# Start-up load order and first weight selection, last-batch store in pieces, and the place of one bx-split step on the Vector engine

A Trainium2 kernel in raw Bass, reviewed for correctness before it was run.

## The reference

~~~python
import numpy as np
import jax
import jax.numpy as jnp
def _softmax(x, axis=-1):
    return jax.nn.softmax(x, axis=axis)
def _gelu(x):
    return jax.nn.gelu(x, approximate=True)
def _silu(x):
    return jax.nn.silu(x)
def _sigmoid(x):
    return jax.nn.sigmoid(x)
def _layernorm(x, axis=-1, eps=1e-05):
    m = jnp.mean(x, axis=axis, keepdims=True)
    v = jnp.var(x, axis=axis, keepdims=True)
    return (x - m) / jnp.sqrt(v + eps)
def _scatter_add(tgt, idx, src, axis=0):
    return tgt.at[idx].add(src)
def _segment_sum(src, seg, n):
    return jax.ops.segment_sum(src, seg, n)
kernel_name = 'mk_cond_resid_d2_seqx_r2_be1dff'
def setup_inputs(seed: int=0):
    np.random.seed(seed)
    _w = jnp.asarray
    def _rec_inputs():
        import jax
        import jax.numpy as jnp
        _rk = jax.random.key(seed)
        x = -7.109e-05 + 0.9999 * jax.random.normal(jax.random.fold_in(_rk, 1), (64, 128, 2048), jnp.float32)
        _lenS = 128 - jax.random.randint(jax.random.fold_in(_rk, 7), (64,), 0, max(1, 128 // 4) + 1, jnp.int32)
        _lenS2 = 128 - jax.random.randint(jax.random.fold_in(_rk, 8), (64,), 0, max(1, 128 // 4) + 1, jnp.int32)
        itok_B_0_15 = jax.random.randint(jax.random.fold_in(_rk, 11), (64,), 0, 16, jnp.int32)
        itok_B_4_50 = jax.random.randint(jax.random.fold_in(_rk, 12), (64,), 4, 51, jnp.int32)
        return (x, itok_B_0_15, itok_B_4_50)
    x, itok_B_0_15, itok_B_4_50 = _rec_inputs()
    def _L0_cond_setup():
        import jax, jax.numpy as jnp
        import numpy as np
        B, C, T = (64, 128, 2048)
        S, D = (16, 128)
        key = jax.random.key(seed)
        k1, k2, k3 = jax.random.split(key, 3)
        x = jax.random.normal(k1, (B, C, T), dtype=jnp.float32)
        condition = jax.random.randint(k2, (B,), 0, S, dtype=jnp.int64)
        bound = float(np.sqrt(6.0 / C))
        weights = jax.random.uniform(k3, (S, C, D), dtype=jnp.float32, minval=-bound, maxval=bound)
        return {'x': x, 'condition': condition, 'weights': weights}
    _L0_cond_all = _L0_cond_setup()
    _L0_cond_in = {k: v for k, v in _L0_cond_all.items() if k in ('weights',)}
    del _L0_cond_all
    def _L1_cond_setup():
        import jax, jax.numpy as jnp
        import numpy as np
        RANK = 16
        ALPHA = 16.0
        SCALING = ALPHA / RANK
        key = jax.random.key(seed)
        k1, k2, k3, k4 = jax.random.split(key, 4)
        batch, n_tok, d_in, d_out, n_adapters, rank = (8, 1024, 2048, 2048, 64, RANK)
        x = jax.random.normal(k1, (batch, n_tok, d_in), dtype=jnp.float32)
        A = jax.random.normal(k2, (n_adapters, d_out, rank), dtype=jnp.float32) * 0.02
        B = jax.random.normal(k3, (n_adapters, rank, d_in), dtype=jnp.float32)
        adapter_ids = jax.random.randint(k4, (batch,), 0, n_adapters, dtype=jnp.int32)
        return {'x': x, 'A': A, 'B': B, 'adapter_ids': adapter_ids}
    _L1_cond_all = _L1_cond_setup()
    _L1_cond_in = {k: v for k, v in _L1_cond_all.items() if k in ('A', 'B')}
    del _L1_cond_all
    return {'x': x, 'itok_B_0_15': itok_B_0_15, 'itok_B_4_50': itok_B_4_50, 'L0_cond_weights': _L0_cond_in['weights'], 'L1_cond_A': _L1_cond_in['A'], 'L1_cond_B': _L1_cond_in['B']}
def reference(x, itok_B_0_15, itok_B_4_50, L0_cond_weights, L1_cond_A, L1_cond_B):
    import jax
    import jax.numpy as jnp
    def _L0_cond_ref(x, condition, weights):
        import jax, jax.numpy as jnp
        import numpy as np
        B, C, T = (64, 128, 2048)
        S, D = (16, 128)
        W = weights[condition]
        return jnp.einsum('bct,bcd->bdt', x, W)
    def _L1_cond_ref(x, A, B, adapter_ids):
        import jax, jax.numpy as jnp
        import numpy as np
        RANK = 16
        ALPHA = 16.0
        SCALING = ALPHA / RANK
        B_req = B[adapter_ids]
        A_req = A[adapter_ids]
        Bx = jnp.einsum('bni,bri->bnr', x, B_req)
        out = jnp.einsum('bnr,bor->bno', Bx, A_req)
        return out * SCALING
    x = x + _L0_cond_ref(x, itok_B_0_15, L0_cond_weights)
    x = x + _L1_cond_ref(x, L1_cond_A, L1_cond_B, itok_B_4_50)
    return x
_drawn_inputs = setup_inputs
def setup_inputs(seed=0):
    import zlib
    import numpy as np
    out = dict(_drawn_inputs(seed))
    spreads = {}
    factors = {}
    for name, (base, spread) in spreads.items():
        noise = np.random.default_rng([zlib.crc32(name.encode()), seed]).standard_normal(out[name].shape)
        drawn = base * np.exp(spread * noise) if base else spread * noise
        out[name] = jnp.asarray(drawn.astype(out[name].dtype))
    for name, factor in factors.items():
        out[name] = (out[name] * factor).astype(out[name].dtype)
    return out
~~~

## The kernel before

This version passed the check below.

~~~python
from contextlib import ExitStack
import concourse.bass as bass
from concourse import mybir
F32 = mybir.dt.float32
BF16 = mybir.dt.bfloat16
I32 = mybir.dt.int32
ALU = mybir.AluOpType
ACT = mybir.ActivationFunctionType
AX = mybir.AxisListType
P = 128
GROUPS = 4
SLOTS = 4
BX_PARTS = 3
UPDATE_LAG = 3
KSLOTS = 8
NPART = KSLOTS + BX_PARTS
def build(nc, x, cond, adapter, w, ab, out):
    BATCHES, C, T = x.shape
    EXPERTS = w.shape[1]
    ADAPTERS = ab.shape[0]
    CHUNKS = T // P
    R = ab.shape[2] // (2 * CHUNKS)
    CPG = CHUNKS // GROUPS
    GW = CPG * P
    BLOCKS = BATCHES // SLOTS
    assert C == P and KSLOTS * R == P and GW * 4 == 2048 and BATCHES % SLOTS == 0
    with ExitStack() as ctx:
        def sb(name, shape, dt):
            return ctx.enter_context(nc.sbuf_tensor(name, shape, dt))
        def psum(name, shape, dt):
            return ctx.enter_context(nc.psum_tensor(name, shape, dt))
        def sem(name):
            return ctx.enter_context(nc.semaphore(name))
        ids_cond = sb("ids_cond", [1, BATCHES], I32)
        ids_adapter = sb("ids_adapter", [1, BATCHES], I32)
        w_table = sb("w_table", [P, EXPERTS * C], F32)
        ident_f32 = sb("ident_f32", [P, P], F32)
        ident_bf16 = sb("ident_bf16", [P, P], BF16)
        x_sb = [sb(f"x_sb{s}", [P, T], F32) for s in range(SLOTS)]
        ab_sb = [sb(f"ab_sb{s}", [P, 2, CHUNKS, R], F32) for s in range(SLOTS)]
        y_sb = [sb(f"y_sb{s}", [P, T], F32) for s in range(SLOTS)]
        z_sb = [sb(f"z_sb{s}", [P, T], F32) for s in range(SLOTS)]
        w_sel = [sb(f"w_sel{s}", [P, C], F32) for s in range(2)]
        y_rem = [sb(f"y_rem{s}", [P, T], F32) for s in range(2)]
        y_part3 = [sb(f"y_part3{s}", [P, T], BF16) for s in range(2)]
        ab_parts = [sb(f"ab_parts{s}", [P, CHUNKS, NPART, R], BF16) for s in range(SLOTS)]
        ab_rem = sb("ab_rem", [P, 2, CHUNKS, R], F32)
        at_sb = [sb(f"at_sb{s}", [P, T], BF16) for s in range(2)]
        bx = sb("bx", [P, R], F32)
        bx_rem = sb("bx_rem", [P, R], F32)
        bx_parts = sb("bx_parts", [P, KSLOTS, R], BF16)
        bxt_sb = [sb(f"bxt_sb{s}", [P, P], BF16) for s in range(2)]
        y_ps = [psum(f"y_ps{s}", [P, GW], F32) for s in range(2)]
        z_ps = [psum(f"z_ps{s}", [P, GW], F32) for s in range(2)]
        at_ps = [psum(f"at_ps{s}", [P, 2 * GW], BF16) for s in range(2)]
        bx_ps = [psum(f"bx_ps{s}", [P, 512], F32) for s in range(2)]
        tables_loaded = sem("tables_loaded")
        ids_loaded = sem("ids_loaded")
        x_loaded = [sem(f"x_loaded{s}") for s in range(SLOTS)]
        ab_loaded = [sem(f"ab_loaded{s}") for s in range(SLOTS)]
        z_stored = [sem(f"z_stored{s}") for s in range(SLOTS)]
        zeroed = sem("zeroed")
        ident_ready = sem("ident_ready")
        w_ready = sem("w_ready")
        y_summed = sem("y_summed")
        y_copied = sem("y_copied")
        y_rem_ready = sem("y_rem_ready")
        y_part3_ready = sem("y_part3_ready")
        ab_part1 = sem("ab_part1")
        ab_rem_ready = sem("ab_rem_ready")
        ab_part2 = sem("ab_part2")
        ab_part3 = sem("ab_part3")
        a_slots_full = sem("a_slots_full")
        at_turned = sem("at_turned")
        at_copied = sem("at_copied")
        bx_summed = sem("bx_summed")
        bx_split = sem("bx_split")
        bxt_turned = sem("bxt_turned")
        bxt_copied = sem("bxt_copied")
        z_summed = sem("z_summed")
        z_ready = sem("z_ready")
        BX_OPS = 5
        def live(k):
            return not isinstance(k, int) or 0 <= k < BATCHES
        def wait(eng, semaphore, value):
            if not isinstance(value, int) or value > 0:
                eng.wait_ge(semaphore, value)
        def turn(q, u, lag):
            return q - 1 if u < lag else q
        def lagged(k, q, u, g, lag):
            if g >= lag:
                return k, q, u, g - lag
            return k - 1, turn(q, u, 1), (u - 1) % SLOTS, g - lag + GROUPS
        def steps(eng, step, first_block, end_block, last):
            for k in range(SLOTS * first_block):
                step(k, k // SLOTS, k % SLOTS)
            with eng.Fori(first_block, end_block) as q:
                for u in range(SLOTS):
                    step(q * SLOTS + u, q, u)
            for k in range(SLOTS * end_block, last + 1):
                step(k, k // SLOTS, k % SLOTS)
        LAST = BATCHES + 2
        block = ctx.enter_context(nc.Block())
        @block.sync
        def _(sp):
            def load(b, s):
                sp.dma_start(x_sb[s][:, :], x[bass.ds(b, 1)].rearrange("o c t -> (o c) t")).then_inc(x_loaded[s], 16)
                a = sp.value_load(ids_adapter[0:1, bass.ds(b, 1)], min_val=0, max_val=ADAPTERS - 1)
                sp.dma_start(ab_sb[s][:, :, :, :].rearrange("p m j r -> p (m j r)"),
                             ab[bass.ds(a, 1)].rearrange("o p f -> (o p) f")).then_inc(ab_loaded[s], 16)
            sp.dma_start(ids_adapter[:, :], adapter).then_inc(ids_loaded, 16)
            sp.dma_start(ids_cond[:, :], cond).then_inc(ids_loaded, 16)
            sp.dma_start(w_table[:, :], w.rearrange("c e d -> c (e d)")).then_inc(tables_loaded, 16)
            sp.wait_ge(ids_loaded, 32)
            for b in range(SLOTS):
                load(b, b)
            def step(k, q, u):
                if live(k - 3):
                    s = (u - 3) % SLOTS
                    sp.wait_ge(z_ready, (k - 2) * GROUPS)
                    sp.dma_start(out[bass.ds(k - 3, 1)].rearrange("o p f -> (o p) f"),
                                 z_sb[s][:, :]).then_inc(z_stored[s], 16)
                if live(k) and (not isinstance(k, int) or live(k + SLOTS)):
                    sp.wait_ge(y_summed, (k + 1) * GROUPS)
                    sp.wait_ge(ab_rem_ready, k + 1)
                    sp.wait_ge(ab_part1, k + 1)
                    load(k + SLOTS, u)
            steps(sp, step, 1, BLOCKS - 1, LAST)
            for s in range(SLOTS):
                sp.wait_ge(z_stored[s], 16 * BLOCKS)
        @block.tensor
        def _(pe):
            def project(k, u, g):
                bank, m = bx_ps[(u - 1) % 2], (u - 1) % 2
                if g == 0:
                    wait(pe, bxt_copied, k - 2)
                    pe.wait_ge(ab_part3, k)
                pe.wait_ge(y_part3_ready, (k - 1) * GROUPS + g + 1)
                part1 = y_sb[(u - 1) % SLOTS][:, :].bitcast(BF16)
                part2 = y_rem[m][:, :].bitcast(BF16)
                for j in range(g * CPG, (g + 1) * CPG):
                    upper = slice(2 * P * j + 1, 2 * P * (j + 1), 2)
                    b_parts = ab_parts[(u - 1) % SLOTS][:, j, KSLOTS:NPART, :]
                    for n, y_part in enumerate((part1[:, upper], part2[:, upper],
                                                y_part3[m][:, j * P:(j + 1) * P])):
                        mm = nc.tensor.matmul(bank[:, 0:BX_PARTS * R], y_part, b_parts,
                                              start=(j == 0 and n == 0),
                                              stop=(j == CHUNKS - 1 and n == 2))
                if g == GROUPS - 1:
                    mm.then_inc(bx_summed, 1)
            def turn_a(k, u, g):
                parts = ab_parts[(u - 1) % SLOTS]
                if g == 0:
                    pe.wait_ge(a_slots_full, k)
                wait(pe, at_copied, (k - 1) * GROUPS + g - 1)
                for c in range(CPG):
                    mm = nc.tensor.transpose(at_ps[g % 2][:, c * P:(c + 1) * P],
                                             parts[:, g * CPG + c, 0:KSLOTS, :].rearrange("p s r -> p (s r)"),
                                             ident_bf16[:, :])
                mm.then_inc(at_turned, 1)
            def turn_bx(k, u):
                pe.wait_ge(bx_split, (k - 1) * BX_OPS)
                nc.tensor.transpose(bx_ps[u % 2][:, 128:128 + P // 2].bitcast(BF16),
                                    bx_parts[:, :, :].rearrange("p s r -> p (s r)"),
                                    ident_bf16[:, :]).then_inc(bxt_turned, 1)
            def main(k, q, u, g):
                if g == 0:
                    pe.wait_ge(x_loaded[u], (q + 1) * 16)
                    pe.wait_ge(w_ready, k + 1)
                wait(pe, y_copied, k * GROUPS + g - 1)
                for c in range(CPG):
                    j = g * CPG + c
                    mm = nc.tensor.matmul(y_ps[g % 2][:, c * P:(c + 1) * P], x_sb[u][:, j * P:(j + 1) * P],
                                          w_sel[u % 2][:, :], start=True, stop=True)
                mm.then_inc(y_summed, 1)
            def update(k, u, g):
                if g == 0:
                    pe.wait_ge(bxt_copied, k - 1)
                pe.wait_ge(at_copied, (k - 2) * GROUPS + g + 1)
                wait(pe, z_ready, (k - 2) * GROUPS + g - 1)
                for c in range(CPG):
                    j = g * CPG + c
                    mm = nc.tensor.matmul(z_ps[g % 2][:, c * P:(c + 1) * P], at_sb[u % 2][:, j * P:(j + 1) * P],
                                          bxt_sb[u % 2][:, :], start=True, stop=True)
                mm.then_inc(z_summed, 1)
            def step(k, q, u):
                for g in range(GROUPS):
                    if live(k - 1):
                        project(k, u, g)
                        turn_a(k, u, g)
                    if live(k):
                        main(k, q, u, g)
                    if live(k - 2) and g == 2:
                        turn_bx(k, u)
                    k2, _, u2, g2 = lagged(k, q, u, g, UPDATE_LAG)
                    if live(k2 - 2):
                        update(k2, u2, g2)
            pe.wait_ge(ident_ready, 2)
            steps(pe, step, 1, BLOCKS, LAST)
        @block.scalar
        def _(act):
            def copy_at(k, u, g):
                wait(act, z_summed, (k - 3) * GROUPS + g + 1)
                act.wait_ge(at_turned, (k - 1) * GROUPS + g + 1)
                nc.scalar.activation(at_sb[(u - 1) % 2][:, g * GW:(g + 1) * GW], at_ps[g % 2][:, 0:GW],
                                     ACT.Copy).then_inc(at_copied, 1)
            def copy_bxt(k, u):
                wait(act, z_summed, (k - 3) * GROUPS)
                act.wait_ge(bxt_turned, k - 1)
                nc.scalar.activation(bxt_sb[u % 2][:, :], bx_ps[u % 2][:, 128:128 + P // 2].bitcast(BF16),
                                     ACT.Copy).then_inc(bxt_copied, 1)
            def copy_y(k, u, g):
                if g == 0:
                    wait(act, z_ready, (k - 3) * GROUPS)
                    wait(act, bx_summed, k - 3)
                act.wait_ge(y_summed, k * GROUPS + g + 1)
                nc.scalar.activation(y_sb[u][:, g * GW:(g + 1) * GW], y_ps[g % 2][:, :],
                                     ACT.Copy).then_inc(y_copied, 1)
            def cast(s, n, source, done):
                nc.scalar.activation(ab_parts[s][:, :, n:NPART:KSLOTS, :].rearrange("p j m r -> p m j r"),
                                     source[:, :, :, :], ACT.Copy).then_inc(done, 1)
            def round_ab(b, q, s, part):
                if part == 1:
                    act.wait_ge(ab_loaded[s], (q + 1) * 16)
                    wait(act, bx_summed, b - 3)
                    wait(act, at_turned, (b - 3) * GROUPS)
                    cast(s, 0, ab_sb[s], ab_part1)
                else:
                    act.wait_ge(ab_rem_ready, b + 1)
                    cast(s, 1, ab_rem, ab_part2)
            def repeat_a(k, u, g):
                parts = ab_parts[u]
                if g == 2:
                    act.wait_ge(ab_part3, k + 1)
                    act.wait_ge(ab_part2, k + 1)
                    nc.scalar.activation(parts[:, :, 3:6, :], parts[:, :, 0:3, :], ACT.Copy)
                if g == 3:
                    nc.scalar.activation(parts[:, :, 6:8, :], parts[:, :, 0:2, :], ACT.Copy).then_inc(a_slots_full, 1)
            def step(k, q, u):
                for g in range(GROUPS):
                    if live(k - 1):
                        copy_at(k, u, g)
                    if live(k + 1) and g in (0, 3):
                        round_ab(k + 1, q + (u + 1) // SLOTS, (u + 1) % SLOTS, 1 if g == 0 else 2)
                    if live(k):
                        copy_y(k, u, g)
                    if live(k - 2) and g == 2:
                        copy_bxt(k, u)
                    if live(k) and g in (1, 2):
                        repeat_a(k, u, g + 1)
            round_ab(0, 0, 0, 1)
            round_ab(0, 0, 0, 2)
            steps(act, step, 1, BLOCKS - 1, LAST)
        @block.vector
        def _(dve):
            def split_bx(k, u, op):
                done = (k - 1) * BX_OPS + op
                if op == 0:
                    dve.wait_ge(bx_summed, k)
                    ins = nc.vector.tensor_reduce(
                        bx[:, :], bx_ps[(u - 1) % 2][:, 0:BX_PARTS * R].rearrange("p (m r) -> p r m", r=R),
                        AX.X, ALU.add)
                else:
                    dve.wait_ge(bx_split, done)
                if op == 1:
                    wait(dve, bxt_turned, k - 1)
                    ins = nc.vector.tensor_copy(bx_parts[:, 0:3, :], bx[:, None, :].broadcast_to((P, 3, R)))
                if op == 2:
                    ins = nc.vector.tensor_tensor(bx_rem[:, :], bx[:, :], bx_parts[:, 0, :], ALU.subtract)
                if op == 3:
                    ins = nc.vector.tensor_copy(bx_parts[:, 3:6, :], bx_rem[:, None, :].broadcast_to((P, 3, R)))
                if op == 4:
                    ins = nc.vector.tensor_tensor(bx_parts[:, 6:8, :], bx_rem[:, None, :].broadcast_to((P, 2, R)),
                                                  bx_parts[:, 3:5, :], ALU.subtract)
                ins.then_inc(bx_split, 1)
            def y_remainder(k, u, g):
                if g == 0:
                    wait(dve, bx_summed, k - 1)
                    wait(dve, y_part3_ready, (k - 1) * GROUPS)
                dve.wait_ge(y_copied, k * GROUPS + g + 1)
                cols = slice(g * GW, (g + 1) * GW)
                upper = slice(2 * g * GW + 1, 2 * (g + 1) * GW, 2)
                nc.vector.tensor_tensor(y_rem[u % 2][:, cols], y_sb[u][:, cols], y_sb[u][:, :].bitcast(BF16)[:, upper],
                                        ALU.subtract).then_inc(y_rem_ready, 1)
            def part3_ab(k, u):
                dve.wait_ge(ab_part2, k + 1)
                parts = ab_parts[u][:, :, :, :].rearrange("p j m r -> p m j r")
                nc.vector.tensor_tensor(parts[:, 2:NPART:KSLOTS], ab_rem[:, :, :, :], parts[:, 1:NPART:KSLOTS],
                                        ALU.subtract).then_inc(ab_part3, 1)
            def add_z(k, q, u, g):
                s = (u - 2) % SLOTS
                if g == 0:
                    wait(dve, z_stored[s], turn(q, u, 2) * 16)
                dve.wait_ge(z_summed, (k - 2) * GROUPS + g + 1)
                cols = slice(g * GW, (g + 1) * GW)
                nc.vector.tensor_tensor(z_sb[s][:, cols], z_ps[g % 2][:, :], y_sb[s][:, cols],
                                        ALU.add).then_inc(z_ready, 1)
            def step(k, q, u):
                for g in range(GROUPS):
                    k2, q2, u2, g2 = lagged(k, q, u, g, UPDATE_LAG + 1)
                    if live(k2 - 2):
                        add_z(k2, q2, u2, g2)
                    if live(k - 1) and g == GROUPS - 1:
                        split_bx(k, u, 0)
                    if live(k - 2) and g < 2:
                        split_bx(k - 1, (u - 1) % SLOTS, 2 if g == 0 else 4)
                    if live(k):
                        y_remainder(k, u, g)
                    if live(k - 1) and g == GROUPS - 1:
                        split_bx(k, u, 1)
                    if live(k - 2) and g == 0:
                        split_bx(k - 1, (u - 1) % SLOTS, 3)
                    if live(k) and g == 0:
                        part3_ab(k, u)
            steps(dve, step, 2, BLOCKS, LAST)
        @block.gpsimd
        def _(pool):
            nc.gpsimd.memset(ident_f32[:, :], 0.0).then_inc(zeroed, 1)
            nc.gpsimd.memset(ident_bf16[:, :], 0.0).then_inc(zeroed, 1)
            pool.wait_ge(zeroed, 2)
            for ident in (ident_f32, ident_bf16):
                nc.gpsimd.affine_select(out=ident[:, :], in_=ident[:, :], compare_op=ALU.not_equal, fill=1.0, base=0,
                                        pattern=[[-1, P]], channel_multiplier=1).then_inc(ident_ready, 1)
            pool.wait_ge(ident_ready, 2)
            pool.wait_ge(ids_loaded, 32)
            pool.wait_ge(tables_loaded, 16)
            def select_w(b, m):
                e = pool.value_load(ids_cond[0:1, bass.ds(b, 1)], min_val=0, max_val=EXPERTS - 1)
                nc.gpsimd.tensor_tensor(w_sel[m][:, :], w_table[:, bass.ds(e * C, C)], ident_f32[:, :],
                                        ALU.add).then_inc(w_ready, 1)
            def remainder_ab(b, s):
                pool.wait_ge(ab_part1, b + 1)
                wait(pool, ab_part3, b)
                wait(pool, ab_part2, b)
                nc.gpsimd.tensor_tensor(ab_rem[:, :, :, :], ab_sb[s][:, :, :, :],
                                        ab_parts[s][:, :, 0:NPART:KSLOTS, :].rearrange("p j m r -> p m j r"),
                                        ALU.subtract).then_inc(ab_rem_ready, 1)
            def step(k, q, u):
                for g in range(GROUPS):
                    if g == 1 and (not isinstance(k, int) or live(k + 1)):
                        remainder_ab(k + 1, (u + 1) % SLOTS)
                    pool.wait_ge(y_rem_ready, k * GROUPS + g + 1)
                    if g == 0:
                        wait(pool, bx_summed, k - 1)
                        if not isinstance(k, int) or live(k + 1):
                            wait(pool, y_summed, k * GROUPS)
                            select_w(k + 1, (u + 1) % 2)
                    cols = slice(g * GW, (g + 1) * GW)
                    upper = slice(2 * g * GW + 1, 2 * (g + 1) * GW, 2)
                    nc.gpsimd.tensor_tensor(y_part3[u % 2][:, cols], y_rem[u % 2][:, cols],
                                            y_rem[u % 2][:, :].bitcast(BF16)[:, upper],
                                            ALU.subtract).then_inc(y_part3_ready, 1)
            remainder_ab(0, 0)
            select_w(0, 0)
            steps(pool, step, 1, BLOCKS - 1, BATCHES - 1)
def kernel(x, itok_B_0_15, itok_B_4_50, L0_cond_weights, L1_cond_A, L1_cond_B):
    import numpy as np
    import concourse.bacc as bacc
    from concourse.bass_utils import run_bass_kernel_spmd
    x, w = np.asarray(x), np.asarray(L0_cond_weights)
    a, b = np.asarray(L1_cond_A), np.asarray(L1_cond_B)
    batches, c, t = x.shape
    adapters, rank = b.shape[:2]
    chunks = t // P
    a_laid = a.reshape(adapters, chunks, P, rank).transpose(0, 2, 1, 3)
    b_laid = b.reshape(adapters, rank, chunks, P).transpose(0, 3, 2, 1)
    arrays = {
        "x_dram": np.ascontiguousarray(x),
        "cond_dram": np.ascontiguousarray(itok_B_0_15).reshape(1, batches),
        "adapter_dram": np.ascontiguousarray(itok_B_4_50).reshape(1, batches),
        "w_dram": np.ascontiguousarray(w.transpose(1, 0, 2)),
        "ab_dram": np.ascontiguousarray(np.stack([a_laid, b_laid], axis=2)).reshape(adapters, P, -1),
    }
    nc = bacc.Bacc("TRN2", target_bir_lowering=False, num_devices=1)
    ins = [nc.dram_tensor(n, v.shape, mybir.dt.from_np(v.dtype), kind="ExternalInput").ap()
           for n, v in arrays.items()]
    out = nc.dram_tensor("z_dram", (batches, P, t), F32, kind="ExternalOutput").ap()
    build(nc, *ins, out)
    got = run_bass_kernel_spmd(nc, [arrays], core_ids=[0]).results[0]["z_dram"]
    return np.ascontiguousarray(got.reshape(batches, P, chunks, c).transpose(0, 3, 2, 1)).reshape(x.shape)
~~~

## The change

The change shortens both ends of the pipeline. Batch 0's own expert matrix is fetched into `w_first`, so the first matmuls need not wait for the whole expert table, and `x` for batch 0 starts before the ids arrive. The last batch is stored in four column pieces, each as soon as its add is done. On the Vector engine the last step of the bx split runs ahead of the z add, so that TensorE's transpose of bx is released sooner.

~~~diff
--- before.py
+++ after.py
@@ -32,8 +32,9 @@
         def sem(name):
             return ctx.enter_context(nc.semaphore(name))
         ids_cond = sb("ids_cond", [1, BATCHES], I32)
         ids_adapter = sb("ids_adapter", [1, BATCHES], I32)
+        w_first = sb("w_first", [P, C], F32)
         w_table = sb("w_table", [P, EXPERTS * C], F32)
         ident_f32 = sb("ident_f32", [P, P], F32)
         ident_bf16 = sb("ident_bf16", [P, P], BF16)
         x_sb = [sb(f"x_sb{s}", [P, T], F32) for s in range(SLOTS)]
@@ -53,9 +54,10 @@
         y_ps = [psum(f"y_ps{s}", [P, GW], F32) for s in range(2)]
         z_ps = [psum(f"z_ps{s}", [P, GW], F32) for s in range(2)]
         at_ps = [psum(f"at_ps{s}", [P, 2 * GW], BF16) for s in range(2)]
         bx_ps = [psum(f"bx_ps{s}", [P, 512], F32) for s in range(2)]
-        tables_loaded = sem("tables_loaded")
+        w_first_loaded = sem("w_first_loaded")
+        w_table_loaded = sem("w_table_loaded")
         ids_loaded = sem("ids_loaded")
         x_loaded = [sem(f"x_loaded{s}") for s in range(SLOTS)]
         ab_loaded = [sem(f"ab_loaded{s}") for s in range(SLOTS)]
         z_stored = [sem(f"z_stored{s}") for s in range(SLOTS)]
@@ -102,33 +104,43 @@
         LAST = BATCHES + 2
         block = ctx.enter_context(nc.Block())
         @block.sync
         def _(sp):
-            def load(b, s):
+            def load_x(b, s):
                 sp.dma_start(x_sb[s][:, :], x[bass.ds(b, 1)].rearrange("o c t -> (o c) t")).then_inc(x_loaded[s], 16)
+            def load_ab(b, s):
                 a = sp.value_load(ids_adapter[0:1, bass.ds(b, 1)], min_val=0, max_val=ADAPTERS - 1)
                 sp.dma_start(ab_sb[s][:, :, :, :].rearrange("p m j r -> p (m j r)"),
                              ab[bass.ds(a, 1)].rearrange("o p f -> (o p) f")).then_inc(ab_loaded[s], 16)
             sp.dma_start(ids_adapter[:, :], adapter).then_inc(ids_loaded, 16)
             sp.dma_start(ids_cond[:, :], cond).then_inc(ids_loaded, 16)
-            sp.dma_start(w_table[:, :], w.rearrange("c e d -> c (e d)")).then_inc(tables_loaded, 16)
+            load_x(0, 0)
             sp.wait_ge(ids_loaded, 32)
-            for b in range(SLOTS):
-                load(b, b)
+            e = sp.value_load(ids_cond[0:1, 0:1], min_val=0, max_val=EXPERTS - 1)
+            sp.dma_start(w_first[:, :], w[:, bass.ds(e, 1)].rearrange("c o d -> c (o d)")).then_inc(w_first_loaded, 16)
+            load_ab(0, 0)
+            sp.dma_start(w_table[:, :], w.rearrange("c e d -> c (e d)")).then_inc(w_table_loaded, 16)
+            for b in range(1, SLOTS):
+                load_x(b, b)
+                load_ab(b, b)
             def step(k, q, u):
                 if live(k - 3):
                     s = (u - 3) % SLOTS
-                    sp.wait_ge(z_ready, (k - 2) * GROUPS)
-                    sp.dma_start(out[bass.ds(k - 3, 1)].rearrange("o p f -> (o p) f"),
-                                 z_sb[s][:, :]).then_inc(z_stored[s], 16)
+                    pieces = GROUPS if isinstance(k, int) and k - 3 == BATCHES - 1 else 1
+                    for i in range(pieces):
+                        cols = slice(i * T // pieces, (i + 1) * T // pieces)
+                        sp.wait_ge(z_ready, (k - 3) * GROUPS + (i + 1) * GROUPS // pieces)
+                        sp.dma_start(out[bass.ds(k - 3, 1), :, cols].rearrange("o p f -> (o p) f"),
+                                     z_sb[s][:, cols]).then_inc(z_stored[s], 16)
                 if live(k) and (not isinstance(k, int) or live(k + SLOTS)):
                     sp.wait_ge(y_summed, (k + 1) * GROUPS)
                     sp.wait_ge(ab_rem_ready, k + 1)
                     sp.wait_ge(ab_part1, k + 1)
-                    load(k + SLOTS, u)
+                    load_x(k + SLOTS, u)
+                    load_ab(k + SLOTS, u)
             steps(sp, step, 1, BLOCKS - 1, LAST)
             for s in range(SLOTS):
-                sp.wait_ge(z_stored[s], 16 * BLOCKS)
+                sp.wait_ge(z_stored[s], 16 * (BLOCKS if s < SLOTS - 1 else BLOCKS - 1 + GROUPS))
         @block.tensor
         def _(pe):
             def project(k, u, g):
                 bank, m = bx_ps[(u - 1) % 2], (u - 1) % 2
@@ -296,15 +308,17 @@
                 nc.vector.tensor_tensor(z_sb[s][:, cols], z_ps[g % 2][:, :], y_sb[s][:, cols],
                                         ALU.add).then_inc(z_ready, 1)
             def step(k, q, u):
                 for g in range(GROUPS):
+                    if live(k - 2) and g == 1:
+                        split_bx(k - 1, (u - 1) % SLOTS, 4)
                     k2, q2, u2, g2 = lagged(k, q, u, g, UPDATE_LAG + 1)
                     if live(k2 - 2):
                         add_z(k2, q2, u2, g2)
                     if live(k - 1) and g == GROUPS - 1:
                         split_bx(k, u, 0)
-                    if live(k - 2) and g < 2:
-                        split_bx(k - 1, (u - 1) % SLOTS, 2 if g == 0 else 4)
+                    if live(k - 2) and g == 0:
+                        split_bx(k - 1, (u - 1) % SLOTS, 2)
                     if live(k):
                         y_remainder(k, u, g)
                     if live(k - 1) and g == GROUPS - 1:
                         split_bx(k, u, 1)
@@ -322,9 +336,8 @@
                 nc.gpsimd.affine_select(out=ident[:, :], in_=ident[:, :], compare_op=ALU.not_equal, fill=1.0, base=0,
                                         pattern=[[-1, P]], channel_multiplier=1).then_inc(ident_ready, 1)
             pool.wait_ge(ident_ready, 2)
             pool.wait_ge(ids_loaded, 32)
-            pool.wait_ge(tables_loaded, 16)
             def select_w(b, m):
                 e = pool.value_load(ids_cond[0:1, bass.ds(b, 1)], min_val=0, max_val=EXPERTS - 1)
                 nc.gpsimd.tensor_tensor(w_sel[m][:, :], w_table[:, bass.ds(e * C, C)], ident_f32[:, :],
                                         ALU.add).then_inc(w_ready, 1)
@@ -349,10 +362,12 @@
                     upper = slice(2 * g * GW + 1, 2 * (g + 1) * GW, 2)
                     nc.gpsimd.tensor_tensor(y_part3[u % 2][:, cols], y_rem[u % 2][:, cols],
                                             y_rem[u % 2][:, :].bitcast(BF16)[:, upper],
                                             ALU.subtract).then_inc(y_part3_ready, 1)
+            pool.wait_ge(w_first_loaded, 16)
+            nc.gpsimd.tensor_tensor(w_sel[0][:, :], w_first[:, :], ident_f32[:, :], ALU.add).then_inc(w_ready, 1)
             remainder_ab(0, 0)
-            select_w(0, 0)
+            pool.wait_ge(w_table_loaded, 16)
             steps(pool, step, 1, BLOCKS - 1, BATCHES - 1)
 def kernel(x, itok_B_0_15, itok_B_4_50, L0_cond_weights, L1_cond_A, L1_cond_B):
     import numpy as np
     import concourse.bacc as bacc
~~~

## The check

The check is the build for the chip, then a run in the instruction-level simulator with its race detector on. The run must end, and the outputs must be finite and agree with the reference within bounds. The ways it can end:

A. it passes
B. a data race: two accesses to the same memory (SBUF, PSUM or DRAM) that nothing orders, a PSUM bank conflict among them
C. a semaphore race: a wait that different increments can meet, or an increment or clear that is not ordered with a wait and can change what the wait sees
D. deadlock or hang: instructions wait on each other for ever, whether the build finds the cycle, the simulator stops, or the run times out
E. NaN or inf turns up in an output or on the way
F. wrong values: finite, but they differ from the reference by more than the check allows
G. a read of memory that was never written or still holds another tile's data, or an access out of bounds
H. the build refuses the kernel: no space, an operand or instruction that the hardware rules do not allow, or a check of the builder such as low-precision accumulation
I. the chip stops the program with an error

## The review, before the run

**First weight matrix.** The SP queue writes `w_first` once. GpSimd reads it after `pool.wait_ge(w_first_loaded, 16)`, which matches the single DMA.
- The index `e` is read after `sp.wait_ge(ids_loaded, 32)`, which counts both id loads in full.
- `w` is [128, 16, 128]. `w[:, bass.ds(e, 1)]` therefore gives 128 rows of 128 floats at offset 128·e. With e at most 15 it stays in bounds, and `c o d -> c (o d)` merges a dimension of size one.
- `ident_f32` is ready through `pool.wait_ge(ident_ready, 2)`.
- The add raises `w_ready` to 1, as `select_w(0, 0)` did, so `pe.wait_ge(w_ready, k + 1)` keeps its count.

**Expert table.** `w_table` is first read in step 0 by `select_w(1, 1)`, after `pool.wait_ge(w_table_loaded, 16)`. Nothing rewrites it. The overwrite of `w_sel[0]` for batch 2 waits for `y_summed` at 4, when every batch 0 matmul has finished.

**Start-up order and deadlock.** SP blocks only on the ids before it issues all first loads. GpSimd waits for `w_first`, then for `ab_part1`. ScalarE supplies that from `ab_loaded[0]` alone, then waits for `ab_rem_ready`, which GpSimd supplies before it waits for the table. There is no cycle. Reloads of `x_sb` and `ab_sb` keep their three explicit waits, so they did not rely on the old order of `remainder_ab` and `select_w`.

**Stores.** For ordinary batches the wait is (k−3)·4 + 4 = (k−2)·4, as before. At k = 66 the slot is (2−3) mod 4 = 3, and the batch is 63.
- The waits are 253, 254, 255 and 256. `add_z` raises `z_ready` to exactly these after groups 0 to 3.
- The columns are 0:512 up to 1536:2048. A DMA of one piece runs beside the Vector write of the next, but on disjoint columns.
- The four DRAM writes are interleaved by row yet disjoint.

**Store counts.** Slot 3 receives 15 whole stores and 4 pieces, 19·16 = 304. The end wait is 16·(16−1+4) = 304. Other slots receive 16 stores and wait for 256.
- The Vector wait before batch 63 is `turn(16, 1, 2) * 16` = 240.
- The pieces start only after `z_ready` 253, which follows that wait, so they cannot meet it early.
- Several DMAs share one semaphore here, but only their full sum is awaited. The Trainium skill, "DMA: Bandwidth & Descriptors", warns about partial counts; none is used.

**Moved split step.** Operation 4 at g = 1 still follows operation 3 of g = 0 and waits for `bx_split` at its own count. It needs nothing from another engine, so placing it before `add_z` cannot close a cycle.
- Its write to `bx_parts[:, 6:8, :]` is protected from the previous transpose by operation 1's `wait(dve, bxt_turned, k - 1)`.
- The order of operations 0 to 4 and their guards, including the tail step k = 65, are the same.

**Lost transitive order.** This deserves the least trust. `turn_bx` formerly implied that `add_z` of batch k−3, group 1 had finished, and now it does not. Each resource of that add has its own wait:
- `z_ps` is reused only after `wait(pe, z_ready, (k - 2) * GROUPS + g - 1)`.
- `y_sb` is rewritten only after `wait(act, z_ready, (k - 3) * GROUPS)`.
- `z_sb` is read only after SP's `z_ready` wait, and rewritten only after `z_stored`.

The `bx_ps` bank is still ordered: `bx_split` at (k−1)·5 implies that operation 0's read is over, and the next projection waits for `bxt_copied`.

**Space, shapes and numerics.** SBUF use is about 176 KB per partition with the extra 512 bytes, under the usable limit of roughly 208 KiB in the Trainium skill's "SBUF — State Buffer". PSUM still uses eight banks. Batch 0 receives the same sum of weights and identity, and the arithmetic is unchanged.

Chances: A 93%, B 2%, C 1%, D 1%, E 0.3%, F 0.7%, G 0.5%, H 1.2%, I 0.3%.

Forecast: A

## The result

The version passed the check.

## Why

A pass closes the whole. It does not test each wait alone, and no run with a part left out is shown. The reasons below come from counting the code.

**The last batch in four pieces.** At k = 66 SP stores batch 63 from slot 3. The wait `(k - 3) * GROUPS + (i + 1) * GROUPS // pieces` gives 253, 254, 255 and 256. `add_z` for that batch raises `z_ready` to those same values, group by group, and its column ranges of 512 match the pieces. One piece can leave while the Vector engine writes the next 512 columns; the columns are disjoint, so the two never touch the same bytes. A wait one lower would have let a piece read columns still being written: a race.

**The end count.** Slot 3 gets 15 whole stores and four pieces, 19·16 = 304, and `BLOCKS - 1 + GROUPS` is 19. Had the end wait stayed at `16 * BLOCKS`, 256 could be reached while three of the four pieces were still in flight. Before batch 63, the Vector wait on this semaphore is for 240. Each piece is issued after that wait has passed, because `z_ready` 253 follows it, so no piece can help to meet it.

**The first weights.** `pool.wait_ge(w_first_loaded, 16)` stands directly before the only read of `w_first`. The index comes after `sp.wait_ge(ids_loaded, 32)`, the full count of both id loads. The add raises `w_ready` to 1 as the old `select_w(0, 0)` did, so TensorE's `pe.wait_ge(w_ready, k + 1)` needs no change. `pool.wait_ge(w_table_loaded, 16)` stands before `steps`, and the first table read is in step 0. With that line, step 0 reads `w_table` only after the load has landed.

**The moved split step.** Operation 4 now heads g = 1. Operations 2 and 3 of the same batch stand in g = 0, earlier in the same stream, so its wait on `bx_split` can be met. Moved one group further, to the head of g = 0, it would have stood before operations 2 and 3. The Vector engine would then wait for increments that only its own later instructions make: a hang.

**Order lost by the move.** `turn_bx` no longer implies that `add_z` of batch k−3, group 1, has finished. Nothing depended on it:
- `z_ps` reuse waits by `wait(pe, z_ready, (k - 2) * GROUPS + g - 1)`.
- `y_sb` reuse waits by `wait(act, z_ready, (k - 3) * GROUPS)`.
- `z_sb` reuse waits on `z_stored`, and its store on `z_ready`.

**Start-up cycle.** GpSimd's `remainder_ab(0, 0)` needs `ab_part1`, which ScalarE makes once `ab_loaded[0]` is full. SP issues that load after waiting only for the ids, so no engine waits on a later act of its own.

**Not settled.** Whether the change saves time is not shown. The slips above are reasoned, not run.

## On a chip

The Trainium skill, "DMA: Bandwidth & Descriptors", says that when two DMAs in flight share one semaphore, a wait for part of the sum can pass before the earlier one has fully landed, and it advises one semaphore per in-flight slot; by the code, the four last pieces share `z_stored[3]` and are awaited only by that slot's full sum of 304. No chip run is shown, so real timing, fp32 matmul numerics on silicon and any gain in speed are open.

## The review in hindsight

The forecast of A was right. Two steps decided it. The first was counting slot 3 with real numbers: 15 whole stores and four pieces make 304, the end wait asks for 304, and the 240 wait comes before any piece is issued. The second was asking what `turn_bx` used to imply about `add_z` and closing each buffer, `z_ps`, `y_sb` and `z_sb`, by a wait of its own.

The start-up path was also traced through all three engines instead of being judged by the names of the new semaphores. No real flaw shows in the counts or in the orderings it relied on.

## What to carry to other kernels

When one transfer is cut into pieces on the same semaphore, recount every wait on that semaphore: the end wait must ask for the new full sum, and each earlier wait, or the increments it counts, must be over before the pieces start. When an instruction moves past another in an engine's stream, list what its semaphore used to imply to other engines, and find for each buffer concerned a wait that still orders it. When one load is split into an early part and a late part, put each new wait before the first read of its own buffer.
